# A change to a kernel

A Trainium2 kernel in raw Bass. Each change is traced through the code before it is run; then its result is given, and at the end why.

## The inputs

The reference program's inputs, by name, type and shape:

~~~text
x: float32 [3125, 32]
src: int32 [100000]
dst: int32 [100000]
edge_attr_3: float32 [100000, 3]
L0_gnn_w: float32 [4, 32, 32]
L0_gnn_fc_w: float32 [1, 64]
L0_gnn_fc_b: float32 [1]
L0_gnn_bias: float32 [32]
L1_gnn_Wq: float32 [32, 32]
L1_gnn_Wk: float32 [32, 32]
L1_gnn_Wv: float32 [32, 32]
L1_gnn_Wo: float32 [32, 32]
L2_gnn_W1: float32 [64, 32, 32]
L2_gnn_R1: float32 [32, 32]
L2_gnn_b1: float32 [32]
L2_gnn_g1: float32 [32]
L2_gnn_be1: float32 [32]
L2_gnn_W2: float32 [64, 32, 32]
L2_gnn_R2: float32 [32, 32]
L2_gnn_b2: float32 [32]
L2_gnn_g2: float32 [32]
L2_gnn_be2: float32 [32]
L2_gnn_W3: float32 [64, 32, 32]
L2_gnn_R3: float32 [32, 32]
L2_gnn_b3: float32 [32]
L2_gnn_g3: float32 [32]
L2_gnn_be3: float32 [32]
L3_gnn_Wq: float32 [4, 32, 32]
L3_gnn_Wk: float32 [4, 32, 32]
L3_gnn_Wv: float32 [4, 32, 32]
L3_gnn_Wout: float32 [32, 32]
~~~

## The kernel

This version passes the check below. Parts that the changes do not touch are left out, as marked.

~~~python
import concourse.bass as bass
from concourse import mybir
from contextlib import ExitStack
FP = mybir.dt.float32
BF = mybir.dt.bfloat16
I32 = mybir.dt.int32
U8 = mybir.dt.uint8
ALU = mybir.AluOpType
ACT = mybir.ActivationFunctionType
AX = mybir.AxisListType
P = 128
NODES = 3125
EDGES = 100000
F = 32
H = 4
NT = (NODES + P - 1) // P
# ... lines 17 to 21 left out
R = 8
MAXBLOCKS = (EDGES + R * NODES) // R
G = (MAXBLOCKS + P - 1) // P
NB = G * P
# ... lines 26 to 30 left out
class Chain:
    def __init__(self, eng, sem):
        self.eng, self.sem, self.n = eng, sem, 0
    def __call__(self, ins):
        ins.then_inc(self.sem, 1)
        self.n += 1
        self.eng.wait_ge(self.sem, self.n)
    def add(self, ins):
        ins.then_inc(self.sem, 1)
        self.n += 1
    def sync(self):
        self.eng.wait_ge(self.sem, self.n)
def build(nc, A, out, D, upto=99):
    ctx = ExitStack()
    with ctx:
        def sb(name, shape, dt=FP):
            return ctx.enter_context(nc.sbuf_tensor(name, shape, dt))
        def sem(name):
            return ctx.enter_context(nc.semaphore(name))
        bank = [ctx.enter_context(nc.psum_tensor(f"bank{i}", [P, 512], FP)) for i in range(8)]
        ident = sb("ident", [P, P])
        identb = sb("identb", [P, P], BF)
        iota_i = sb("iota_i", [P, P], I32)
        iota_b = sb("iota_b", [P, P], BF)
        below = sb("below", [P, P])
        above = sb("above", [P, P])
# ... lines 57 to 60 left out
        def carve(n, dt=FP, parts=P):
            k = n if dt in (FP, I32) else (n + 1) // 2
# ... lines 63 to 65 left out
        key_i = [carve(ET, I32, EP) for _ in range(2)]
# ... lines 67 to 70 left out
        tmp_i = carve(ET, I32, EP)
# ... lines 72 to 74 left out
        def carve2(n, dt=FP, parts=P):
            k = n if dt in (FP, I32) else (n + 1) // 2
# ... lines 77 to 90 left out
        pos_st = [sb(f"pos_st{u}", [EP, 2, EB], I32) for u in range(2)]
# ... lines 92 to 95 left out
        nblk_i = sb("nblk_i", [P, NT], I32)
        start = [sb(f"start{k}", [P, NT]) for k in range(2)]
        start_i = [sb(f"start_i{k}", [P, NT], I32) for k in range(2)]
        last_i = [sb(f"last_i{k}", [P, NT], I32) for k in range(2)]
        tot = sb("tot", [P, NT])
        zero = sb("zero", [P, 512])
# ... lines 102 to 104 left out
        s_load = sem("s_load"); s_const = sem("s_const"); s_pool = sem("s_pool")
        s_dve = sem("s_dve"); s_gate = sem("s_gate")
        s_fill = sem("s_fill"); s_filled = sem("s_filled"); s_keys = sem("s_keys")
        s_oh = sem("s_oh"); s_hist = sem("s_hist"); s_histall = sem("s_histall")
        s_nblk = sem("s_nblk"); s_prefix = sem("s_prefix"); s_start = sem("s_start")
        s_base0 = sem("s_base0"); s_flag = sem("s_flag")
        s_oh2 = sem("s_oh2"); s_T = sem("s_T"); s_ohT = sem("s_ohT"); s_key = sem("s_key")
        s_cp = [sem(f"s_cp{k}") for k in range(2)]; s_acc = [sem(f"s_acc{k}") for k in range(2)]
        s_look = sem("s_look"); s_rank = sem("s_rank"); s_pick = sem("s_pick"); s_bl = sem("s_bl"); s_pay = sem("s_pay")
        s_pos = sem("s_pos"); s_sc = [sem(f"s_sc{u}") for u in range(2)]
# ... lines 115 to 123 left out
        comb = sb("comb", [P, G * 32])
        fill0 = comb[:, 0:1024]
        lnm = sb("lnm", [P, NT])
# ... lines 127 to 145 stand in the diff
        w3 = sb("w3", [F, 3, H * F]); w3T = sb("w3T", [F, 3, H * F]); wout = sb("wout", [F, F])
        wqk = sb("wqk", [F, H * F]); wvo = sb("wvo", [F, H * F]); wvocat = sb("wvocat", [P, F])
        cw = sb("cw", [P, 16, F]); cr = sb("cr", [F, 3, F]); cb = sb("cb", [F, 9])
        sel = sb("sel", [H, 2, P]); sel_i = sb("sel_i", [H, 2, P], I32)
        mask = sb("mask", [P, P // R, 16]); mask_i = comb[:, 1024:1024 + 2 * P].bitcast(I32).rearrange("p (b k) -> p b k", b=P // R)
        prt_i = sb("prt_i", [P, 1], I32); prt_f = sb("prt_f", [P, 1])
# ... lines 152 to 167 left out
        m12 = [fill_all[:, u * 2048:(u + 1) * 2048].rearrange("p (j c) -> p j c", j=R) for u in range(2)]
# ... lines 169 to 174 left out
        bn = sb("bn", [F, 8])
        NW = 26
        s_slread = sem("s_slread"); s_yn = sem("s_yn")
# ... lines 178 to 184 stand in the diff
        s_tp = sem("s_tp"); s_tc = sem("s_tc"); s_tabr = sem("s_tabr"); s_tabw = sem("s_tabw")
        s_stage = sem("s_stage"); s_rows = [[sem(f"s_rows{l}_{u}") for u in range(2)] for l in range(6)]
        s_prod = sem("s_prod"); s_raw = sem("s_raw"); s_scored = sem("s_scored"); s_bmax = sem("s_bmax"); s_dif = sem("s_dif")
        s_exp = sem("s_exp"); s_ev = sem("s_ev"); s_den = sem("s_den"); s_wv = sem("s_wv"); s_part = sem("s_part")
        s_partT = sem("s_partT"); s_penr = sem("s_penr"); s_carry = sem("s_carry"); s_runmax = sem("s_runmax")
        s_dd = sem("s_dd"); s_ww = sem("s_ww"); s_w0 = sem("s_w0"); s_wx = sem("s_wx"); s_wE = sem("s_wE")
        s_den1 = sem("s_den1"); s_denS = sem("s_denS"); s_num1 = sem("s_num1"); s_numS = sem("s_numS")
        s_back = sem("s_back"); s_outst = sem("s_outst"); s_outw = [sem(f"s_outw{u}") for u in range(2)]
        s_comb = sem("s_comb"); s_norm = sem("s_norm"); s_aT = sem("s_aT"); s_aTc = sem("s_aTc"); s_fin = sem("s_fin")
        s_xb = sem("s_xb"); s_b12 = sem("s_b12"); s_m12 = sem("s_m12"); s_tb = sem("s_tb"); s_tsb = sem("s_tsb")
        s_msg = sem("s_msg"); s_agg = sem("s_agg"); s_y = sem("s_y"); s_yc = sem("s_yc"); s_bnv = sem("s_bnv"); s_bns = sem("s_bns")
        s_xT = sem("s_xT"); s_xTp = sem("s_xTp"); s_cw = sem("s_cw"); s_cwuse = sem("s_cwuse"); s_xout = sem("s_xout"); s_done = sem("s_done")
        CH = [(c, min(4, NT - c)) for c in range(0, NT, 4)]
        NCH = len(CH)
        ATT = {0: 0, 1: 1, 5: 2}
        CONV = {2: 0, 3: 1, 4: 2}
        TABF = {0: 36, 1: 64, 2: F, 3: F, 4: F, 5: F}
# ... lines 202 to 207 stand in the diff
            body(0, 0, 0)
            with eng.Fori(0, (G - 1) // 2) as i:
                body(2 * i + 1, 1, i)
                body(2 * i + 2, 0, i + 1)
        def batches(eng, body):
            body(0, 0)
            body(1, 1)
            with eng.Fori(1, SORTS // 2) as i:
# ... lines 216 to 219 left out
        def _(sp):
            n = 0
            for k, name in enumerate(("src", "dst")):
                sp.dma_start(key_i[k], A[name].rearrange("(p t) -> p t", p=EP)).then_inc(s_load, 16)
            with nc.allow_non_contiguous_dma(reason="single columns of a few small vectors"):
                W = []
                W.append(sp.dma_start(x[:, 0:NT - 1, :], A["x"][0:(NT - 1) * P, :].rearrange("(t p) f -> p t f", p=P)))
                W.append(sp.dma_start(w0[:, :, :], A["L0_gnn_w"].rearrange("h f o -> f h o")))
                W.append(sp.dma_start(w0cat[:, :], A["L0_gnn_w"].rearrange("h f o -> (h f) o")))
                W.append(sp.dma_start(fcw[:, :, :], A["L0_gnn_fc_w"].rearrange("a (s o) -> a s o", s=2).to_broadcast([F, 2, F])))
                W.append(sp.dma_start(fcb[:, :], A["L0_gnn_fc_b"].rearrange("(a b) -> a b", b=1).to_broadcast([P, 1])))
                W.append(sp.dma_start(bias0[:, :], A["L0_gnn_bias"].rearrange("(a b) -> a b", a=1).to_broadcast([P, F])))
                for i, name in enumerate(("Wk", "Wv", "Wq")):
                    W.append(sp.dma_start(wkvq[:, i * F:(i + 1) * F], A["L1_gnn_" + name]))
                W.append(sp.dma_start(wo[:, :], A["L1_gnn_Wo"]))
                for i, name in enumerate(("Wq", "Wk", "Wv")):
                    W.append(sp.dma_start(w3[:, i, :].rearrange("f (h o) -> f h o", h=H), A["L3_gnn_" + name].rearrange("h f o -> f h o")))
                W.append(sp.dma_start(wout[:, :], A["L3_gnn_Wout"]))
                for i in range(3):
                    W.append(sp.dma_start(cr[:, i, :], A[f"L2_gnn_R{i + 1}"]))
                    for j, name in enumerate(("b", "g", "be")):
                        W.append(sp.dma_start(cb[:, 3 * i + j:3 * i + j + 1], A[f"L2_gnn_{name}{i + 1}"].rearrange("(c a) -> c a", a=1)))
# ... lines 242 to 245 left out
                sp.dma_start(x[0:LASTN, NT - 1, :], A["x"][(NT - 1) * P:NODES, :]).then_inc(s_xl, 16)
            sp.dma_start(attr, A["edge_attr_3"].rearrange("(p t) c -> p (t c)", p=EP)).then_inc(s_load, 16)
            sp.wait_ge(s_fill, 4)
            sp.dma_start(D["slots0"].rearrange("(g c) a -> g (c a)", g=G), comb[0:G, 0:1024]).then_inc(s_filled, 16)
            sp.dma_start(D["slots1"].rearrange("(g c) a -> g (c a)", g=G), fill[0:G, :, :].rearrange("p c a -> p (c a)")).then_inc(s_filled, 16)
            for k in range(2):
                sp.dma_start(D[f"flags{k}"].rearrange("(g c) a -> g (c a)", g=G), zero[0:G, 0:P]).then_inc(s_filled, 16)
# ... lines 253 to 255 left out
            def load_groups(k):
                sp.dma_start(flg[:, :], D[f"flags{k}"].rearrange("(g p) a -> g (p a)", p=P)).then_inc(s_slots, 16)
                w = 4 if k else 1
                sp.dma_start(comb[:, 0:G * R * w].rearrange("p (g c) -> p g c", g=G),
# ... lines 260 to 269 stand in the diff
                rowsrc = (tab[:, 0:NT * f].rearrange("p (t c) -> p t c", c=f) if l in (0, 1) else h[:, :, :])
                sp.dma_start(D[f"tab{l}"][0:NT * P, :].rearrange("(t p) c -> p t c", p=P), rowsrc).then_inc(s_tabw, 16)
# ... lines 272 to 278 stand in the diff
                src = out_st if l in ATT else cout
                def store(g, u, o):
# ... lines 281 to 287 stand in the diff
            for l in range(LAYERS):
                if l < 2:
                    if l:
                        sp.wait_ge(s_done, 1)
                    load_groups(l)
                if l in CONV:
# ... lines 294 to 299 stand in the diff
            sp.dma_start(out[0:(NT - 1) * P, :].rearrange("(t p) f -> p t f", p=P), x[:, 0:NT - 1, :]).then_inc(s_xout, 16)
            sp.dma_start(out[(NT - 1) * P:NODES, :], x[0:LASTN, NT - 1, :]).then_inc(s_xout, 16)
            sp.wait_ge(s_xout, 32)
        @block.gpsimd
        def _(pool):
            c = Chain(pool, s_pool)
            c.add(nc.gpsimd.memset(ident[:, :], 0.0))
            c.add(nc.gpsimd.memset(below[:, :], 1.0))
            c.add(nc.gpsimd.memset(above[:, :], 1.0))
            c.add(nc.gpsimd.memset(ones[:, :], 1.0))
            c(nc.gpsimd.iota(iota_i[:, :], pattern=[[1, P]], base=0, channel_multiplier=0))
            nc.gpsimd.affine_select(out=ident[:, :], in_=ident[:, :], compare_op=ALU.not_equal, fill=1.0, base=0,
# ... lines 312 to 314 left out
            nc.gpsimd.affine_select(out=above[:, :], in_=above[:, :], compare_op=ALU.is_gt, fill=0.0, base=0,
# ... lines 316 to 320 left out
            nc.gpsimd.iota(prt_i[:, :], pattern=[[0, 1]], base=0, channel_multiplier=1).then_inc(s_const, 1)
# ... lines 322 to 331 left out
            for k in range(2):
                for t in range(NT):
                    n = P if t < NT - 1 else LASTN
                    pool.indirect_dma_start(
                        out=D[f"flags{k}"], out_offset=bass.IndirectOffsetOnAxis(ap=start_i[k][0:n, t:t + 1], axis=0),
                        in_=ones[0:n, 0:1], in_offset=None).then_inc(s_flag, 16)
            def scatter(g, u):
                gates[0] = g
                gate((s_pos, g + 1))
                for j in range(EB):
                    pool.indirect_dma_start(
                        out=D["slots1"], out_offset=bass.IndirectOffsetOnAxis(ap=pos_st[u][:, 1, j:j + 1], axis=0),
                        in_=pay_st[u][:, j, :], in_offset=None).then_inc(s_sc[u], 16)
                    pool.indirect_dma_start(
# ... lines 346 to 369 stand in the diff
                if l == 1:
                    pool.wait_ge(s_slread, 1)
                w = PF[l] + H if l in ATT else F
                for t in range(NT):
                    pool.indirect_dma_start(
                        out=comb[:, t * w:(t + 1) * w], out_offset=None, in_=D[f"blk{l}"],
                        in_offset=bass.IndirectOffsetOnAxis(ap=last_i[0 if l == 0 else 1][:, t:t + 1], axis=0)).then_inc(s_comb, 16)
        @block.vector
        def _(dve):
# ... lines 379 to 383 left out
            v.memset(zero[:, :], 0.0).then_inc(s_fill, 1)
            dve.wait_ge(s_const, 8)
            c.add(v.tensor_copy(identb[:, :], ident[:, :]))
            c.add(v.tensor_copy(iota_b[:, :], iota_i[:, :]))
            c(v.memset(onesb[:, :], 1.0))
            v.memset(x[:, NT - 1, :], 0.0).then_inc(s_xpad, 1)
            c.add(v.memset(eps[:, :], EPS))
# ... lines 391 to 396 stand in the diff
            dve.wait_ge(s_w, 16 * NW)
            for i in range(2):
                c(v.tensor_tensor(wtmp[:, :, :], w0[:, :, :], fcw[:, i:i + 1, :].to_broadcast([F, H, F]), ALU.mult))
# ... lines 400 to 411 left out
            def onehots(g, u, done):
                for k in range(2):
                    v.tensor_tensor(ohlo[k][u], iota_b[0:EP, None, :].to_broadcast([EP, EB, P]),
                                    lo_b[k][:, bass.ds(g * EB, EB)].unsqueeze(2).to_broadcast([EP, EB, P]),
                                    ALU.is_equal).then_inc(done, 1)
                    v.tensor_tensor(ohhi[k][u], iota_b[0:EP, None, 0:NT].to_broadcast([EP, EB, NT]),
                                    hi_b[k][:, bass.ds(g * EB, EB)].unsqueeze(2).to_broadcast([EP, EB, NT]),
                                    ALU.is_equal).then_inc(done, 1)
            def count(g, u):
                if not (isinstance(g, int) and g < 2):
# ... lines 422 to 425 left out
            for k in range(2):
# ... lines 427 to 435 left out
                c(v.tensor_tensor(start[k][:, :], start[k][:, :], tot[:, :], ALU.subtract))
# ... lines 437 to 443 left out
            def columns(g, u):
                onehots(g, u, s_oh2)
                for k in range(2):
                    v.tensor_copy(lo_st[u][:, k, :], lo_b[k][:, bass.ds(g * EB, EB)]).then_inc(s_oh2, 1)
                    v.tensor_scalar(hi_st[u][:, k, :], hi_b[k][:, bass.ds(g * EB, EB)], 128.0, None, ALU.mult).then_inc(s_oh2, 1)
                    v.tensor_copy(keys_st[u][:, k, :], key_f[k][:, bass.ds(g * EB, EB)]).then_inc(s_oh2, 1)
            def positions(g, u):
                dve.wait_ge(s_key, g + 1)
                for k in range(2):
                    for j in range(EB):
                        v.scalar_tensor_tensor(junk[:, k * EB + j, :], keyrow[k][j], keys_st[u][:, k, j:j + 1],
                                               below[0:EP, 0:EP], ALU.is_equal, ALU.mult,
# ... lines 456 to 463 left out
                if not (isinstance(g, int) and g < 2):
                    dve.wait_ge(s_sc[u], (g - u) * (EB * 16))
                v.tensor_copy(pay_st[u][:, :, :], payload[:, bass.ds(g * EB, EB), :]).then_inc(s_pay, 1)
                v.tensor_copy(srt_st[u][:, :], key_f[1][:, bass.ds(g * EB, EB)]).then_inc(s_pay, 1)
# ... lines 468 to 475 left out
            with dve.Fori(1, SORTS // 2) as i:
# ... lines 477 to 487 left out
            c(v.reciprocal(rcnt[:, :], rcnt[:, :]))
            dve.wait_ge(s_xl, 16)
# ... lines 490 to 501 stand in the diff
                c(v.tensor_scalar(valid[:, :, :], slot, float(DUMMY), None, ALU.is_lt))
                c(v.tensor_scalar(pen[:, :, :], valid[:, :, :], -1.0, BIG, ALU.add, ALU.mult))
                if k:
                    for n, (j, fld) in enumerate((j, fld) for j in range(R) for fld in range(4)):
                        dve.wait_ge(s_slT, n + 1)
                        dst = idx_c[:, 0:G, j] if fld == 0 else attr_c[:, fld - 1, :, j]
                        v.tensor_copy(dst, bank[4 + n % 2][:, 0:G]).then_inc(s_slc, 1)
                    dve.wait_ge(s_slc, 32)
# ... lines 510 to 515 left out
                        for kk in range(4):
                            c(v.tensor_scalar(line, a, -1.0, 1.0 + kk, ALU.mult, ALU.add))
                            c(v.scalar_tensor_tensor(hats[:, :, d, kk], a, 1.0 - kk, line, ALU.add, ALU.min))
# ... lines 519 to 525 stand in the diff
                c(v.tensor_reduce(lnm[:, :], x[:, :, :], AX.X, ALU.add))
                c(v.tensor_scalar(lnm[:, :], lnm[:, :], 1.0 / F, None, ALU.mult))
                c(v.tensor_tensor(cx, x[:, :, :], lnm[:, :].unsqueeze(2).to_broadcast([P, NT, F]), ALU.subtract))
# ... lines 529 to 533 left out
                c(v.tensor_tensor(cx, cx, lns[:, :].unsqueeze(2).to_broadcast([P, NT, F]), ALU.mult))
# ... lines 535 to 540 left out
            def node_tables(l):
                a, f, q, w = ATT[l], TABF[l], QF[l], WAYS[l]
# ... lines 543 to 557 left out
                        v.tensor_copy(qt[:, t:t + m, F:], ps[:, :, F:]).then_inc(s_tc, 1)
                dve.wait_ge(s_tc, 2 * NCH * (a + 1))
                c.sync()
# ... lines 561 to 571 stand in the diff
                    dve.wait_ge(s_stage, l * (G + 2))
                for u in range(2):
                    stage(l, u, u)
# ... lines 575 to 582 stand in the diff
                        v.scalar_tensor_tensor(sc_[:, :, :], dif[:, :, :], 0.2, dif[:, :, :], ALU.mult, ALU.max).then_inc(s_raw, 1)
                    elif l == 1:
                        pr = prod[:, 0:R * F].rearrange("p (r c) -> p r c", c=F)
                        v.tensor_tensor(pr, X[:, :, 0:F], Q.unsqueeze(1).to_broadcast([P, R, F]), ALU.mult).then_inc(s_prod, 1)
                        dve.wait_ge(s_prod, n)
                        v.tensor_reduce(sc_[:, :, :].rearrange("p r h -> p (r h)"), prod[:, 0:R * F].rearrange("p (a c) -> p a c", c=F // H), AX.X, ALU.add).then_inc(s_raw, 1)
                    else:
                        pr = prod[:, :].rearrange("p (r h c) -> p r h c", h=H, c=F)
                        v.tensor_tensor(pr, X.unsqueeze(2).to_broadcast([P, R, H, F]),
                                        Q.rearrange("p (h c) -> p h c", h=H).unsqueeze(1).to_broadcast([P, R, H, F]), ALU.mult).then_inc(s_prod, 1)
# ... lines 593 to 595 left out
                    v.tensor_tensor(sc_[:, :, :], sc_[:, :, :], pen[:, bass.ds(g, 1), :].rearrange("p a r -> p (a r)").unsqueeze(2).to_broadcast([P, R, H]), ALU.add).then_inc(s_scored, 1)
                    dve.wait_ge(s_scored, n)
                    if not (isinstance(g, int) and g == 0 and a == 0):
# ... lines 599 to 601 left out
                    v.tensor_tensor(dif[:, :, :], sc_[:, :, :], stat[:, H:2 * H].unsqueeze(1).to_broadcast([P, R, H]), ALU.subtract).then_inc(s_dif, 1)
                def weigh(g, u):
                    n = a * G + g + 1
                    dve.wait_ge(s_exp, n)
                    v.tensor_tensor(ex[:, :, :], ex[:, :, :], valid[:, bass.ds(g, 1), :].rearrange("p a r -> p (a r)").unsqueeze(2).to_broadcast([P, R, H]), ALU.mult).then_inc(s_ev, 1)
                    dve.wait_ge(s_ev, n)
                    v.tensor_reduce(stat[:, 0:H], ex[:, :, :].rearrange("p r h -> p h r"), AX.X, ALU.add).then_inc(s_den, 1)
                def sums(g, u):
                    n = a * G + g + 1
                    X = rows[u][:, 0:R * f].rearrange("p (r c) -> p r c", c=f)
                    if l == 1:
                        pr = prod[:, 0:R * F].rearrange("p (r h c) -> p r h c", h=H, c=F // H)
                        v.tensor_tensor(pr, X[:, :, F:2 * F].rearrange("p r (h c) -> p r h c", h=H),
                                        ex[:, :, :].unsqueeze(3).to_broadcast([P, R, H, F // H]), ALU.mult).then_inc(s_wv, 1)
                        dve.wait_ge(s_wv, n)
                        v.tensor_reduce(part[:, 0:F], prod[:, 0:R * F].rearrange("p (r c) -> p c r", c=F), AX.X, ALU.add).then_inc(s_part, 1)
                    else:
                        pr = prod[:, :].rearrange("p (r h c) -> p r h c", h=H, c=F)
                        v.tensor_tensor(pr, X[:, :, 0:F].unsqueeze(2).to_broadcast([P, R, H, F]),
                                        ex[:, :, :].unsqueeze(3).to_broadcast([P, R, H, F]), ALU.mult).then_inc(s_wv, 1)
# ... lines 622 to 625 left out
                def carry_max(g):
                    n = a * G + g + 1
                    sm = same[0:H, bass.ds(g * P, P)]
# ... lines 629 to 635 left out
                    v.tensor_tensor(dd[:, 0, :], bank[1][0:H, P:2 * P], runmax[:, 1:P + 1], ALU.subtract).then_inc(s_dd, 1)
                    v.tensor_tensor(dd[:, 1, :], runmax[:, 0:P], runmax[:, 1:P + 1], ALU.subtract).then_inc(s_dd, 1)
                    dve.wait_ge(s_dd, 3 * n - 1)
                    v.tensor_scalar(dd[:, 1, :], dd[:, 1, :], 0.0, None, ALU.min).then_inc(s_dd, 1)
                def carry_den(g, u):
                    n = a * G + g + 1
                    sm = same[0:H, bass.ds(g * P, P)]
# ... lines 643 to 656 left out
                def body(g, u, o):
                    scores(g, u, o)
                    carry_max(g - 1)
                    weigh(g, u)
                    carry_den(g - 1, 1 - u)
                    sums(g, u)
                    carry_num(g - 1, 1 - u)
# ... lines 664 to 672 left out
            def attention_nodes(l):
# ... lines 674 to 680 left out
                for hh in range(H):
                    m = pf // H
                    v.tensor_tensor(cm[:, :, hh * m:(hh + 1) * m], cm[:, :, hh * m:(hh + 1) * m],
                                    cm[:, :, pf + hh:pf + hh + 1].to_broadcast([P, NT, m]), ALU.mult).then_inc(s_norm, 1)
# ... lines 685 to 689 left out
                if l == 0:
                    v.tensor_tensor(x[:, :, :], x[:, :, :], bias0[:, None, :].to_broadcast([P, NT, F]), ALU.add).then_inc(s_done, 1)
# ... lines 692 to 694 left out
            def convolution(l):
                q = CONV[l]
                dve.wait_ge(s_stage, l * (G + 2))
# ... lines 698 to 700 left out
                def body(g, u, o):
                    n = q * G + g + 1
                    X = rows[u][:, 0:R * F].rearrange("p (j c) -> p j c", c=F)
                    hat = hats[:, bass.ds(g * R, R), :, :]
                    if not (isinstance(g, int) and g < 2 and q == 0):
                        dve.wait_ge(s_tb, n - 2)
                    v.tensor_tensor(b12[:, :, :].rearrange("p j (b a) -> p j b a", b=4),
                                    hat[:, :, 2, :].unsqueeze(3).to_broadcast([P, R, 4, 4]),
                                    hat[:, :, 1, :].unsqueeze(2).to_broadcast([P, R, 4, 4]), ALU.mult).then_inc(s_b12, 1)
                    dve.wait_ge(s_b12, n)
                    v.tensor_tensor(m12[u].rearrange("p j (b k) -> p j b k", k=16), b12[:, :, :].unsqueeze(2).to_broadcast([P, R, P // R, 16]),
                                    mask[:, :, :].unsqueeze(1).to_broadcast([P, R, P // R, 16]), ALU.mult).then_inc(s_m12, 1)
                    dve.wait_ge(s_rows[l][u], (o + 1) * (R * 16))
                    v.tensor_tensor(xb[u], X.unsqueeze(2).to_broadcast([P, R, 4, F]),
                                    hat[:, :, 0, :].unsqueeze(3).to_broadcast([P, R, 4, F]), ALU.mult).then_inc(s_xb, 1)
                    dve.wait_ge(s_xb, n)
                    stage(l, g + 2, u)
                    if not (isinstance(g, int) and g < 2):
                        scan(g - 2, u)
                def scan(g, u):
                    n = q * G + g + 1
                    dve.wait_ge(s_msg, n)
# ... lines 723 to 736 left out
            def conv_nodes(l):
# ... lines 738 to 741 left out
                v.tensor_tensor(cm, cm, rcnt[:, :].unsqueeze(2).to_broadcast([P, NT, F]), ALU.mult).then_inc(s_yn, 1)
# ... lines 743 to 752 left out
                v.tensor_scalar(var, var, 1.0 / NODES, None, ALU.mult).then_inc(s_bnv, 1)
# ... lines 754 to 765 left out
            for l in range(LAYERS):
# ... lines 767 to 772 left out
                if l in ATT:
# ... lines 774 to 780 left out
        def _(pe):
            mm = nc.tensor.matmul
            pe.wait_ge(s_fill, 4)
            for k in range(2):
                mm(hist[k], zero[:, 0:P], zero[:, 0:NT], start=True, stop=False)
            def count(g, u):
                pe.wait_ge(s_oh, 4 * g + 4)
                for k in range(2):
                    for j in range(EB):
                        last = mm(hist[k], ohlo[k][u][:, j, :], ohhi[k][u][:, j, :], start=False, stop=False)
                last.then_inc(s_hist, 1)
            batches(pe, count)
            for k in range(2):
                mm(hist[k], zero[:, 0:P], zero[:, 0:NT], start=False, stop=True).then_inc(s_histall, 1)
            for k in range(2):
# ... lines 796 to 798 left out
                mm(bank[3][:, 0:NT], above[:, :], nblk[k][:, :], start=True, stop=True)
                mm(bank[3][:, NT:2 * NT], ones[:, :], nblk[k][:, :], start=True, stop=True).then_inc(s_prefix, 1)
            pe.wait_ge(s_start, 2)
            for k in range(2):
                mm(hist[k], ident[:, :], start[k][:, :], start=True, stop=True).then_inc(s_acc[k], 1)
            def rank(g, u):
                first = isinstance(g, int) and g == 0
                pe.wait_ge(s_oh2, 10 * g + 10)
                for k in range(2):
                    if k or not first:
# ... lines 809 to 812 left out
                for j in range(EB):
                    for k in range(2):
                        pe.wait_ge(s_cp[k], EB * g + j + 1)
                        mm(hist[k], ohlo[k][u][:, j, :], ohhi[k][u][:, j, :], start=False, stop=True,
                           skip_group_check=True).then_inc(s_acc[k], 1)
                if not first:
                    pe.wait_ge(s_pick, 2 * g)
                for k in range(2):
                    pe.wait_ge(s_ohT, 2 * g + k + 1)
                    for j in range(EB):
                        last = mm(look[k][:, j, :], ohloT[k][:, j, :], base_sb[k][:, j, :], start=True, stop=True)
                    last.then_inc(s_look, 1)
                if not first:
                    pe.wait_ge(s_rank, 16 * g)
                for k in range(2):
                    for j in range(EB):
                        lo = lo_st[u][:, k, j:j + 1].to_broadcast([EP, EP])
                        hi = hi_st[u][:, k, j:j + 1].to_broadcast([EP, EP])
                        mm(keyrow[k][j], lo, identb[0:EP, 0:EP], start=True, stop=False)
                        last = mm(keyrow[k][j], hi, identb[0:EP, 0:EP], start=False, stop=True)
                last.then_inc(s_key, 1)
            batches(pe, rank)
            tr = nc.tensor.transpose
            def bank_ours(i):
                mm(bank[i][0:F, 0:1], zero[:, 0:F], zero[:, 0:1], start=True, stop=True)
            pe.wait_ge(s_wT, 3)
            pe.wait_ge(s_rank, 16 * SORTS)
            for hh in range(H):
                one = slice(hh * F, (hh + 1) * F)
                mm(bank[3][0:F, hh * F:(hh + 1) * F], w3T[:, 0, one], w3T[:, 1, one], start=True, stop=True)
                last = mm(bank[3][0:F, P + hh * F:P + (hh + 1) * F], w3T[:, 2, one], wout[:, :], start=True, stop=True)
            last.then_inc(s_wp, 1)
            def prepare(k):
# ... lines 846 to 854 stand in the diff
                        if n >= 2:
                            pe.wait_ge(s_slc, n - 1)
                        view = fill_all[0:G, j * 512:(j + 1) * 512].rearrange("g (s c) -> g s c", c=4)
                        tr(bank[4 + n % 2][:, 0:G], view[:, :, fld], ident[0:G, 0:G]).then_inc(s_slT, 1)
            def h_transposed(n):
                pe.wait_ge(s_h, n + 1)
                for i, (t, m) in enumerate(CH):
                    if i >= 2:
                        pe.wait_ge(s_hTc, NCH * n + i - 1)
                    for k in range(m):
                        last = tr(bank[4 + i % 2][0:F, k * P:(k + 1) * P], h[:, t + k, :], ident[:, :])
                    last.then_inc(s_hTp, 1)
            def node_tables(l):
                a, w = ATT[l], WAYS[l]
                wt = {0: wa, 1: wkvq, 5: wqk}[l]
                pe.wait_ge(s_hTc, NCH * ((0, 1, 2, 5).index(l) + 1))
                for i, (t, m) in enumerate(CH):
                    if i >= 2:
                        pe.wait_ge(s_tc, 2 * NCH * a + 2 * (i - 1))
                    for k in range(m):
                        last = mm(bank[6 + i % 2][:, k * w:(k + 1) * w], hT[:, (t + k) * P:(t + k + 1) * P], wt[:, :], start=True, stop=True)
# ... lines 876 to 881 stand in the diff
                    pe.wait_ge(s_part, n)
                    tr(bank[0][0:pf, 0:P], part[:, 0:pf], ident[:, :])
                    tr(bank[1][0:H, 0:P], stat[:, 0:H], ident[:, :])
                    tr(bank[1][0:H, P:2 * P], stat[:, H:2 * H], ident[:, :]).then_inc(s_partT, 1)
                def outward(g, u):
                    n = a * G + g + 1
                    pe.wait_ge(s_w0, n)
                    mm(bank[2][:, 0:2 * P], sel[:, 0 if pf == P else 1, :], ww[:, :, :].rearrange("p a b -> p (a b)"),
# ... lines 890 to 892 left out
                    if not (isinstance(g, int) and g == 0):
                        pe.wait_ge(s_outst, l * G + g)
                    if pf < P:
# ... lines 896 to 910 stand in the diff
                w = pf + H
                wt = {0: w0cat, 1: wo, 5: wvocat}[l]
                cm = comb[:, 0:NT * w].rearrange("p (t c) -> p t c", c=w)
                pe.wait_ge(s_norm, 4 * (a + 1))
                pe.wait_ge(s_vod, 64)
                def products(i):
                    t, m = CH[i]
                    pe.wait_ge(s_aTc, NCH * a + i + 1)
                    for k in range(m):
                        n = t + k
                        last = mm(bank[6 + n // 16][:, (n % 16) * F:(n % 16 + 1) * F], aT[i % 2][0:pf, k * P:(k + 1) * P], wt[:, :], start=True, stop=True)
                    return last
                for i, (t, m) in enumerate(CH):
                    for k in range(m):
                        last = tr(bank[4 + i % 2][0:pf, k * P:(k + 1) * P], cm[:, t + k, 0:pf], ident[:, :])
# ... lines 926 to 929 left out
            def convolution(l):
                q = CONV[l]
                pe.wait_ge(s_cw, 16 * (q + 1))
                def outer(g, u):
# ... lines 934 to 936 left out
                    if not (isinstance(g, int) and g == 0):
                        pe.wait_ge(s_tsb, n - 1)
                    for j in range(R):
                        last = mm(bank[4 + j // 2][:, (j % 2) * 2 * P:(j % 2 + 1) * 2 * P], xb[u][:, j, :, :].rearrange("p k c -> p (k c)"),
                                  m12[u][:, j, :], start=True, stop=True)
                    last.then_inc(s_tb, 1)
                def weights(g, u):
                    n = q * G + g + 1
                    pe.wait_ge(s_tsb, n)
                    if not (isinstance(g, int) and g == 0):
                        pe.wait_ge(s_agg, n - 1)
                    for k in range(16):
                        last = mm(bank[2][0:F, 0:P], cw[:, k, :], tsb[u][:, k, :], start=(k == 0), stop=(k == 15))
                    last.then_inc(s_msg, 1)
                def back(g, u):
                    n = q * G + g + 1
                    pe.wait_ge(s_agg, n)
                    if not (isinstance(g, int) and g == 0):
                        pe.wait_ge(s_outst, l * G + g)
                    bank_ours(3)
                    tr(bank[3][:, 0:F], aggS[u][:, :], ident[0:F, 0:F]).then_inc(s_back, 1)
                def body(g, u, o):
                    outer(g, u)
                    if not (isinstance(g, int) and g == 0):
                        weights(g - 1, 1 - u)
                        if not (isinstance(g, int) and g == 1):
                            back(g - 2, u)
# ... lines 964 to 966 left out
                with pe.Fori(1, (G - 1) // 2) as i:
# ... lines 968 to 972 left out
            def conv_nodes(l):
# ... lines 974 to 976 left out
                for i, (t, m) in enumerate(CH):
                    if i >= 2:
                        pe.wait_ge(s_yc, NCH * q + i - 1)
                    last = mm(bank[4 + i % 2][0:F, 0:m * P], cr[:, q, :], hT[:, t * P:(t + m) * P], start=True, stop=False)
                    for k in range(m):
                        last = mm(bank[4 + i % 2][0:F, k * P:(k + 1) * P], cm[:, t + k, :], ident[:, :], start=False, stop=(k == m - 1))
                    last.then_inc(s_y, 1)
                pe.wait_ge(s_xT, q + 1)
                for i, (t, m) in enumerate(((0, 16), (16, NT - 16))):
                    for k in range(m):
                        last = tr(bank[6 + i][:, k * F:(k + 1) * F], hT[:, (t + k) * P:(t + k + 1) * P], ident[0:F, 0:F])
# ... lines 988 to 1003 left out
        def _(act):
            def rank(g, u):
                first = isinstance(g, int) and g == 0
# ... lines 1007 to 1021 left out
            def attention(l):
# ... lines 1023 to 1035 left out
                def outs(g, u, o):
                    act.wait_ge(s_back, l * G + g + 1)
                    if not (isinstance(g, int) and g < 2):
                        act.wait_ge(s_outw[u], 16 * (per(u) * l + o))
                    elif l:
                        act.wait_ge(s_outw[u], 16 * per(u) * l)
                    cp(out_st[u][:, 0:pf + H], bank[3][:, 0:pf + H], ACT.Copy).then_inc(s_outst, 1)
                def body(g, u, o):
                    exps(g)
                    carries(g - 1)
                    outs(g - 2, u, o - 1)
                    spread(g - 1)
# ... lines 1048 to 1053 left out
                with act.Fori(2, (G - 1) // 2) as i:
# ... lines 1055 to 1061 left out
            def attention_nodes(l):
                a, pf = ATT[l], PF[l]
# ... lines 1064 to 1066 left out
            def convolution(l):
                q = CONV[l]
                def body(g, u, o):
                    n = q * G + g + 1
                    act.wait_ge(s_tb, n)
                    if not (isinstance(g, int) and g < 2):
                        act.wait_ge(s_msg, n - 2)
                    view = tsb[u].rearrange("p k n -> p n k")
                    for b in range(4):
                        last = cp(view[:, 32 * b:32 * b + 32, :], bank[4 + b][:, :].rearrange("p (n k) -> p n k", k=16), ACT.Copy)
                    last.then_inc(s_tsb, 1)
                    if not (isinstance(g, int) and g < 2):
                        outs(g - 2, u, o - 1)
                def outs(g, u, o):
                    act.wait_ge(s_back, l * G + g + 1)
                    if isinstance(g, int) and g < 2:
                        act.wait_ge(s_outw[u], 16 * per(u) * l)
                    else:
                        act.wait_ge(s_outw[u], 16 * (per(u) * l + o))
# ... lines 1086 to 1090 left out
                with act.Fori(2, (G - 1) // 2) as i:
# ... lines 1092 to 1104 left out
            for l in range(LAYERS):
                if l in (0, 1, 2, 5):
                    layernorm((0, 1, 2, 5).index(l))
                if l in ATT:
# ... lines 1109 to 1113 left out
LAYERS = 6
_NAMES = ["x", "src", "dst", "edge_attr_3"]
_SCRATCH = {
# ... lines 1117 to 1123 stand in the diff
    import numpy as np
    import concourse.bacc as bacc
    from concourse.bass_utils import run_bass_kernel_spmd as run
    nc = bacc.Bacc("TRN2", target_bir_lowering=False, num_devices=1)
    arrays, A = {}, {}
    for n, v in inputs.items():
        a = np.ascontiguousarray(v)
        arrays["in_" + n] = a
        A[n] = nc.dram_tensor("in_" + n, a.shape, mybir.dt.from_np(a.dtype), kind="ExternalInput").ap()
# ... lines 1133 to 1138 stand in the diff
~~~

## The check

Each version is built for the chip and then run in the instruction-level simulator with its race detector on. The run must end, and the outputs must be finite and agree with the reference within bounds. A version can fail by a data race, a semaphore race, a deadlock, NaN or inf, wrong values, a read of memory that it has not written, or a refusal by the build. The simulator fills memory that was never written with NaN and refuses most reads of bytes that still belong to an earlier tile.

## Change 1, to the kernel above

~~~diff
--- before.py
+++ after.py
@@ -127,19 +127,24 @@
         lns = sb("lns", [P, NT])
         rcnt = sb("rcnt", [P, NT])
         eps = sb("eps", [P, 1])
-        idx_a = sb("idx_a", [P, G + 2, R + 1], I32)
+        idx_a = sb("idx_a", [P, G + 2, R], I32)
         idx_c = sb("idx_c", [P, G + 2, R], I32)
         valid = sb("valid", [P, G, R])
         pen = sb("pen", [P, G, R])
         same = sb("same", [F, NB], U8)
-        idx_st = [sb(f"idx_st{u}", [P, R + 1], I32) for u in range(2)]
+        idx_st = [sb(f"idx_st{u}", [P, R], I32) for u in range(2)]
         rows = [sb(f"rows{u}", [P, R * 64]) for u in range(2)]
-        qrow = [sb(f"qrow{u}", [P, P]) for u in range(2)]
+        window = [sb(f"window{u}", [P, P]) for u in range(2)]
+        spread_q = [sb(f"spread_q{u}", [P, P]) for u in range(2)]
+        loc_g = sb("loc_g", [G, P], U8)
+        first_i = sb("first_i", [G, 1], I32)
+        part_f = sb("part_f", [P, 1])
         flg = sb("flg", [G, P])
         cum = sb("cum", [G, P])
-        nodeid = sb("nodeid", [G, P])
+        starts_g = sb("starts_g", [G, 1])
         same_g = sb("same_g", [G, P], U8)
         fill_all = fill[:, :, :].rearrange("p c a -> p (c a)")
+        loc = fill_all.bitcast(U8)[:, 0:(G + 2) * P]
         w0 = sb("w0", [F, H, F]); w0cat = sb("w0cat", [P, F]); fcw = sb("fcw", [F, 2, F]); fcb = sb("fcb", [P, 1])
         bias0 = sb("bias0", [P, F]); wa = sb("wa", [F, 2 * H]); wtmp = sb("wtmp", [F, H, F])
         wkvq = sb("wkvq", [F, 3 * F]); wo = sb("wo", [F, F])
@@ -178,7 +183,7 @@
         done_of = {0: 1, 1: 2, 4: 3, 5: 4}
         s_xpad = sem("s_xpad"); s_xl = sem("s_xl")
         s_w = sem("s_w"); s_sel = sem("s_sel"); s_prep = sem("s_prep"); s_off = sem("s_off"); s_nid = sem("s_nid")
-        s_nidT = sem("s_nidT"); s_same = sem("s_same"); s_samew = sem("s_samew"); s_samer = sem("s_samer"); s_slots = sem("s_slots")
+        s_first = sem("s_first"); s_win = [sem(f"s_win{u}") for u in range(2)]; s_E = sem("s_E"); s_q = sem("s_q"); s_same = sem("s_same"); s_samew = sem("s_samew"); s_samer = sem("s_samer"); s_slots = sem("s_slots")
         s_wT = sem("s_wT"); s_wp = sem("s_wp"); s_vo = sem("s_vo"); s_vod = sem("s_vod")
         s_slT = sem("s_slT"); s_slc = sem("s_slc")
         s_var = sem("s_var"); s_std = sem("s_std"); s_h = sem("s_h"); s_hTp = sem("s_hTp"); s_hTc = sem("s_hTc")
@@ -202,6 +207,7 @@
         QF = {0: H, 1: F, 5: H * F}
         PF = {0: P, 1: F, 5: P}
         WAYS = {0: 2 * H, 1: 3 * F, 5: H * F}
+        tabw = {l: sum(64 if m in ATT else 32 for m in range(l + 1)) for l in range(LAYERS)}
         def per(u):
             return G // 2 + (1 - u)
         def groups(eng, body):
@@ -260,10 +266,18 @@
                              D[f"slots{k}"].rearrange("(g p r) a -> p g (r a)", p=P, r=R)).then_inc(s_slots, 16)
                 if k:
                     sp.dma_start(fill_all[0:G, :], D["slots1"].rearrange("(g c) a -> g (c a)", g=G)).then_inc(s_slots, 16)
-                sp.wait_ge(s_same, k + 1)
+                sp.wait_ge(s_same, 2 * (k + 1))
                 sp.dma_start(D[f"same{k}"].rearrange("(g p) -> g p", p=P), same_g[:, :]).then_inc(s_samew, 16)
-                sp.wait_ge(s_samew, 16 * (k + 1))
+                sp.dma_start(D[f"loc{k}"].rearrange("(g p) -> g p", p=P), loc_g[:, :]).then_inc(s_samew, 16)
+                sp.wait_ge(s_nid, k + 1)
+                sp.dma_start(D[f"first{k}"].rearrange("(g a) -> g a", a=1), first_i[:, :]).then_inc(s_samew, 16)
+                sp.wait_ge(s_samew, 48 * (k + 1))
                 sp.dma_start(same[:, :], D[f"same{k}"].rearrange("(a n) -> a n", a=1).to_broadcast([F, NB])).then_inc(s_samer, 16)
+                if k:
+                    sp.wait_ge(s_slc, 32)
+                load_loc(k)
+            def load_loc(k):
+                sp.dma_start(loc[:, 0:NB], D[f"loc{k}"].rearrange("(a n) -> a n", a=1).to_broadcast([P, NB])).then_inc(s_samer, 16)
             def tables(l):
                 sp.wait_ge(s_tabr, l + 1)
                 f = TABF[l]
@@ -272,7 +286,8 @@
                 sp.dma_start(D[f"tab{l}"][NT * P:NT * P + 1, :], zero[0:1, 0:f]).then_inc(s_tabw, 16)
                 if l in QF:
                     q = QF[l]
-                    sp.dma_start(D[f"q{l}"].rearrange("(t p) c -> p t c", p=P),
+                    sp.dma_start(D[f"q{l}"][NT * P:, :], zero[:, 0:q]).then_inc(s_tabw, 16)
+                    sp.dma_start(D[f"q{l}"][0:NT * P, :].rearrange("(t p) c -> p t c", p=P),
                                  wide[:, 0:NT * q].rearrange("p (t c) -> p t c", c=q)).then_inc(s_tabw, 16)
             def blocks_out(l):
                 w = PF[l] + H if l in ATT else F
@@ -281,7 +296,27 @@
                     sp.wait_ge(s_outst, l * G + g + 1)
                     sp.dma_start(D[f"blk{l}"].rearrange("(g p) c -> g p c", p=P)[bass.ds(g, 1), :, :].rearrange("a p c -> (a p) c"),
                                  src[u][:, 0:w]).then_inc(s_outw[u], 16)
-                groups(sp, store)
+                def fetch(g, u, o):
+                    k = 0 if l == 0 else 1
+                    if not (isinstance(g, int) and g < 2):
+                        sp.wait_ge(s_q, ATT[l] * G + g - 1)
+                    n0 = sp.value_load(D[f"first{k}"].rearrange("(a g) -> a g", a=1)[:, bass.ds(g, 1)], min_val=0, max_val=NODES - 1)
+                    sp.dma_start(window[u][:, 0:QF[l]], D[f"q{l}"][bass.ds(n0, P), :]).then_inc(s_win[u], 16)
+                if l not in ATT:
+                    groups(sp, store)
+                    return
+                sp.wait_ge(s_tabw, tabw[l])
+                fetch(0, 0, 0)
+                fetch(1, 1, 0)
+                store(0, 0, 0)
+                with sp.Fori(1, (G - 1) // 2) as i:
+                    fetch(2 * i, 0, i)
+                    store(2 * i - 1, 1, i - 1)
+                    fetch(2 * i + 1, 1, i)
+                    store(2 * i, 0, i)
+                fetch(G - 1, 0, (G - 1) // 2)
+                store(G - 2, 1, (G - 3) // 2)
+                store(G - 1, 0, (G - 1) // 2)
             sp.wait_ge(s_vo, 1)
             for hh in range(H):
                 sp.dma_start(wvocat[hh * F:(hh + 1) * F, :], wvo[:, hh * F:(hh + 1) * F]).then_inc(s_vod, 16)
@@ -294,6 +329,9 @@
                     if CONV[l]:
                         sp.wait_ge(s_msg, CONV[l] * G)
                     sp.dma_start(cw[:, :, :], A[f"L2_gnn_W{CONV[l] + 1}"].rearrange("(k q) c o -> (q c) k o", q=4)).then_inc(s_cw, 16)
+                if l == 5:
+                    sp.wait_ge(s_msg, 3 * G)
+                    load_loc(1)
                 tables(l)
                 blocks_out(l)
             sp.wait_ge(s_done, LAYERS if LAYERS < 3 else max(2, LAYERS - 2))
@@ -346,24 +384,18 @@
                         out=D["slots0"], out_offset=bass.IndirectOffsetOnAxis(ap=pos_st[u][:, 0, j:j + 1], axis=0),
                         in_=srt_st[u][:, j:j + 1], in_offset=None).then_inc(s_sc[u], 16)
             batches(pool, scatter)
-            tabw = 0
             for l in range(LAYERS):
-                tabw += 48 if l in ATT else 32
                 def gather(g, u, o):
                     gates[0] = SORTS + l * G + g
                     need = [(s_stage, l * (G + 2) + g + 1)]
                     if isinstance(g, int) and g == 0:
-                        need.append((s_tabw, tabw))
+                        need.append((s_tabw, tabw[l]))
                     gate(*need)
                     f = TABF[l]
                     for r in range(R):
                         pool.indirect_dma_start(
                             out=rows[u][:, r * f:(r + 1) * f], out_offset=None, in_=D[f"tab{l}"],
                             in_offset=bass.IndirectOffsetOnAxis(ap=idx_st[u][:, r:r + 1], axis=0)).then_inc(s_rows[l][u], 16)
-                    if l in QF:
-                        pool.indirect_dma_start(
-                            out=qrow[u][:, 0:QF[l]], out_offset=None, in_=D[f"q{l}"],
-                            in_offset=bass.IndirectOffsetOnAxis(ap=idx_st[u][:, R:R + 1], axis=0)).then_inc(s_rows[l][u], 16)
                 groups(pool, gather)
                 pool.wait_ge(s_outw[0], 16 * (G // 2 + 1) * (l + 1))
                 pool.wait_ge(s_outw[1], 16 * (G // 2) * (l + 1))
@@ -391,6 +423,7 @@
             c.add(v.memset(idx_a[:, G:G + 2, :], 0))
             c(v.memset(idx_c[:, G:G + 2, :], 0))
             c.add(v.tensor_single_scalar(sel[:, :, :], sel_i[:, :, :], 0.0, op=ALU.is_equal))
+            c(v.tensor_copy(part_f[:, :], prt_i[:, :]))
             c(v.tensor_single_scalar(prt_i[:, :], prt_i[:, :], R.bit_length() - 1, op=ALU.arith_shift_right))
             c(v.tensor_copy(prt_f[:, :], prt_i[:, :]))
             c(v.tensor_scalar(mask[:, :, :], mask_i, prt_f[:, 0:1], None, ALU.is_equal))
@@ -490,12 +523,11 @@
             def prepare(k):
                 dve.wait_ge(s_slots, 32 if k == 0 else 80)
                 c(v.tensor_tensor_scan(cum[:, :], ones[0:G, :], flg[:, :], 0.0, ALU.mult, ALU.add))
+                v.tensor_copy(starts_g[:, :], cum[:, P - 1:P]).then_inc(s_prep, 1)
                 v.tensor_scalar(same_g[:, :], flg[:, :], -1.0, 1.0, ALU.mult, ALU.add).then_inc(s_same, 1)
-                v.tensor_copy(nodeid[:, 0:1], cum[:, P - 1:P]).then_inc(s_prep, 1)
+                v.tensor_scalar(loc_g[:, :], cum[:, :], cum[:, 0:1], None, ALU.subtract).then_inc(s_same, 1)
                 dve.wait_ge(s_off, k + 1)
-                v.tensor_scalar(nodeid[:, :], cum[:, :], bank[3][0:G, 0:1], -1.0, ALU.add, ALU.add).then_inc(s_nid, 1)
-                dve.wait_ge(s_nidT, k + 1)
-                c.add(v.tensor_copy(idx_a[:, 0:G, R], bank[3][:, 0:G]))
+                v.tensor_scalar(first_i[:, :], cum[:, 0:1], bank[3][0:G, 0:1], -1.0, ALU.add, ALU.add).then_inc(s_nid, 1)
                 w = 4 if k else 1
                 slot = comb[:, 0:G * R * w].rearrange("p (g r c) -> p g r c", r=R, c=w)[:, :, :, 0]
                 c.add(v.tensor_copy(idx_a[:, 0:G, 0:R], slot))
@@ -519,7 +551,7 @@
                     hf = work[:, 0:G * R * 12]
                     v.tensor_scalar(hf, hf, 0.0, None, ALU.max).then_inc(s_slread, 1)
                     dve.wait_ge(s_slread, 1)
-                dve.wait_ge(s_samer, 16 * (k + 1))
+                dve.wait_ge(s_samer, 32 * (k + 1))
             def layernorm(n):
                 cx = comb[:, 0:NT * F].rearrange("p (t f) -> p t f", f=F)
                 sq = wide[:, 0:NT * F].rearrange("p (t f) -> p t f", f=F)
@@ -561,11 +593,16 @@
                 v.memset(runmax[:, P:P + 1], -BIG).then_inc(s_tabr, 1)
             def stage(l, g, u):
                 base = l * (G + 2)
-                src, n = (idx_a, R + 1) if l in ATT else (idx_c, R)
-                v.tensor_copy(idx_st[u][:, 0:n], src[:, bass.ds(g, 1), :].rearrange("p a c -> p (a c)")).then_inc(s_stage, 1)
+                src = idx_a if l in ATT else idx_c
+                if l in ATT:
+                    v.tensor_scalar(spread_q[u][:, :], loc[:, bass.ds(g * P, P)], part_f[:, 0:1], None, ALU.is_equal).then_inc(s_E, 1)
+                v.tensor_copy(idx_st[u][:, :], src[:, bass.ds(g, 1), :].rearrange("p a c -> p (a c)")).then_inc(s_stage, 1)
             def attention(l):
                 a, f, q, pf = ATT[l], TABF[l], QF[l], PF[l]
                 dve.wait_ge(s_tabr, l + 1)
+                if l == 5:
+                    dve.wait_ge(s_samer, 80)
+                c.add(v.memset(loc[:, NB:], 0))
                 c.add(v.memset(numS[1][:, P - 1:P], 0.0))
                 c(v.memset(denS[1][:, P - 1:P], 0.0))
                 if l:
@@ -575,8 +612,9 @@
                 def scores(g, u, o):
                     n = a * G + g + 1
                     X = rows[u][:, 0:R * f].rearrange("p (r c) -> p r c", c=f)
-                    Q = qrow[u][:, 0:q]
-                    dve.wait_ge(s_rows[l][u], (o + 1) * ((R + 1) * 16))
+                    Q = bank[4 + u][:, 0:q]
+                    dve.wait_ge(s_q, n)
+                    dve.wait_ge(s_rows[l][u], (o + 1) * (R * 16))
                     if l == 0:
                         v.tensor_tensor(dif[:, :, :], X[:, :, F:F + H], Q.unsqueeze(1).to_broadcast([P, R, H]), ALU.add).then_inc(s_prod, 1)
                         dve.wait_ge(s_prod, n)
@@ -846,9 +884,7 @@
                 pe.wait_ge(s_prep, k + 1)
                 if k == 0:
                     pe.wait_ge(s_vo, 1)
-                mm(bank[3][0:G, 0:1], above[0:G, 0:G], nodeid[:, 0:1], start=True, stop=True).then_inc(s_off, 1)
-                pe.wait_ge(s_nid, k + 1)
-                tr(bank[3][:, 0:G], nodeid[:, :], ident[0:G, 0:G]).then_inc(s_nidT, 1)
+                mm(bank[3][0:G, 0:1], above[0:G, 0:G], starts_g[:, :], start=True, stop=True).then_inc(s_off, 1)
                 if k:
                     pe.wait_ge(s_slots, 80)
                     for n, (j, fld) in enumerate((j, fld) for j in range(R) for fld in range(4)):
@@ -876,6 +912,10 @@
                     last.then_inc(s_tp, 1)
             def attention(l):
                 a, pf = ATT[l], PF[l]
+                def query(g, u, o):
+                    pe.wait_ge(s_win[u], 16 * (a * per(u) + o + 1))
+                    pe.wait_ge(s_E, a * (G + 2) + g + 1)
+                    mm(bank[4 + u][:, 0:QF[l]], spread_q[u][:, :], window[u][:, 0:QF[l]], start=True, stop=True).then_inc(s_q, 1)
                 def inward(g):
                     n = a * G + g + 1
                     pe.wait_ge(s_den, n)
@@ -896,15 +936,17 @@
                         bank_ours(3)
                     tr(bank[3][:, 0:pf], numS[u][0:pf, :], ident[0:pf, 0:pf])
                     tr(bank[3][:, pf:pf + H], denS[u][:, :], ident[0:H, 0:H]).then_inc(s_back, 1)
-                def body(g, u):
+                def body(g, u, o):
+                    query(g, u, o)
                     outward(g - 1, 1 - u)
                     inward(g)
+                query(0, 0, 0)
                 inward(0)
-                body(1, 1)
-                body(2, 0)
+                body(1, 1, 0)
+                body(2, 0, 1)
                 with pe.Fori(1, (G - 1) // 2) as i:
-                    body(2 * i + 1, 1)
-                    body(2 * i + 2, 0)
+                    body(2 * i + 1, 1, i)
+                    body(2 * i + 2, 0, i + 1)
                 outward(G - 1, 0)
             def attention_nodes(l):
                 a, pf = ATT[l], PF[l]
@@ -1117,7 +1159,7 @@
     "slots0": (NB * R, 1), "slots1": (NB * R, 4), "flags0": (NB, 1), "flags1": (NB, 1),
     "tab0": (DUMMY + 1, 36), "tab1": (DUMMY + 1, 64), "tab2": (DUMMY + 1, F), "tab3": (DUMMY + 1, F),
     "tab4": (DUMMY + 1, F), "tab5": (DUMMY + 1, F),
-    "q0": (NT * P, H), "q1": (NT * P, F), "q5": (NT * P, P),
+    "q0": ((NT + 1) * P, H), "q1": ((NT + 1) * P, F), "q5": ((NT + 1) * P, P),
     "blk0": (NB, P + H), "blk1": (NB, F + H), "blk2": (NB, F), "blk3": (NB, F), "blk4": (NB, F), "blk5": (NB, P + H),
 }
 def kernel(**inputs):
@@ -1133,6 +1175,8 @@
     D = {n: nc.dram_tensor("d_" + n, s, FP, kind="Internal").ap() for n, s in _SCRATCH.items()}
     for k in range(2):
         D[f"same{k}"] = nc.dram_tensor(f"d_same{k}", (NB,), U8, kind="Internal").ap()
+        D[f"loc{k}"] = nc.dram_tensor(f"d_loc{k}", (NB,), U8, kind="Internal").ap()
+        D[f"first{k}"] = nc.dram_tensor(f"d_first{k}", (G,), I32, kind="Internal").ap()
     o = nc.dram_tensor("out", (NODES, F), FP, kind="ExternalOutput").ap()
     build(nc, A, o, D)
     return run(nc, [arrays], core_ids=[0]).results[0]["out"]
~~~

### Trace

**Step 1. The hunks, in order.**
- Buffers: `idx_a` and `idx_st` lose a column, and `qrow` and `nodeid` go. `window`, `spread_q`, `loc_g`, `first_i`, `part_f` and `starts_g` arrive. `loc` is a U8 view of `fill_all`.
- Semaphores: `s_nidT` goes; `s_first`, `s_win[2]`, `s_E` and `s_q` arrive.
- `tabw` becomes a dict of running totals.
- `load_groups`: `loc_g` and `first_i` go to DRAM, `s_samew` reaches 48 per k, and `load_loc` is added.
- `tables`: one more DMA zeroes the tail of `q{l}`.
- `blocks_out`: `fetch` is added and interleaved with `store` on SP.
- Layer loop: `loc` is reloaded at l == 5.
- Pool: the query gather is removed.
- DVE: `part_f`, `prepare`, `stage`, the `loc` memset and `scores` (Q now read from `bank[4 + u]`).
- PE: the transpose goes, `query` is added, and `body` takes `o`.
- DRAM: `q*` grows by 128 rows; `loc{k}` and `first{k}` are new.

**Step 2. Sizes.** MAXBLOCKS = 125000 // 8 = 15625, so G = 123, NB = 15744 and NT = 25. `loc` needs 125·128 = 16000 bytes. `m12` already reaches column 4096 of `fill_all`, which is 16384 bytes, so the view fits. Buffer growth is small: 1024 bytes of `spread_q` and a few small tiles against the removed columns and `nodeid`.

**Step 3. Is the one-hot query right?** `loc_g` is `cum` minus `cum[:, 0:1]`, so it starts at 0 and stays at or below 127. `first_i` is the node of the group's first block. `spread_q[m, p]` is 1 where loc of block p equals m, and the matmul gives `lhsT.T @ rhs`, so row p receives `window[loc[p]]`. The largest window starts at row 3124 and ends at 3251; `q` has 26·128 = 3328 rows, and the last 128 are zeroed by `zero[:, 0:q]`. Values and bounds close. `part_f` copies `prt_i` before the in-place shift, and the Chain call waits between them.

**Step 4. Semaphore totals.** In layer 0 `tables` issues the table rows, the zero row, the q tail and the q body: 4·16 = 64, matching `64 if m in ATT`. `s_samew` gets three increments of 16 per k, hence 48. `s_samer` gets 32 per k, then a fifth DMA gives the 80 awaited at l == 5. `s_same` gets two per `prepare`. All agree.

**Step 5. Can `loc` be overwritten while in use?** `load_loc(1)` follows `sp.wait_ge(s_slc, 32)`, after all 32 transposes out of `fill_all` have been copied. The layer 5 reload follows `sp.wait_ge(s_msg, 3 * G)`; each message follows the `outer` product that reads `m12`. The reads of layer 0 precede `s_done`, on which SP waits before `load_groups(1)`. No overlap shows here.

**Step 6. Can PE overwrite `bank[4 + u]` or DVE overwrite `spread_q[u]` too early?** `scores(g)` waits for `s_q` before it reads Q. `stage` for g + 2 sits in lines left out; for `rows[u]` to be reusable it would belong after `sums(g)`. `s_E` counts G + 2 per attention layer, and `query` awaits `a * (G + 2) + g + 1`, which is consistent. The exact placement is not printed, so nothing further is claimed.

**Step 7. Does the SP order feed the queries in time?** Before the loop SP issues
`fetch(0, 0, 0)`, `fetch(1, 1, 0)`, `store(0, 0, 0)`, and the first trip begins with `fetch(2 * i, 0, i)`, that is, fetch(2). SP executes its waits in program order, so fetch(2) is issued only after `store(0)` has passed `sp.wait_ge(s_outst, l * G + g + 1)`. In layer 0 that is `s_outst` ≥ 1.

What raises `s_outst` to 1? In an attention layer it is ACT's copy in `outs`: `cp(out_st[u]...).then_inc(s_outst, 1)`. ACT's body is
`exps(g)`, `carries(g - 1)`, `outs(g - 2, u, o - 1)`, `spread(g - 1)`.
So outs(0) belongs to body g = 2 and stands after exps(2). ACT's queue is strict FIFO, per the Trainium skill's page on TensorE, and its waits stand in the same stream.

**Step 8. What does exps(2) need?** Its own lines are left out, but it feeds `s_exp` for group 2 from `dif`, which `scores(2)` writes with `s_dif`. `scores(2)` now begins with `dve.wait_ge(s_q, n)`, n = 3 in layer 0. The third `s_q` increment comes from query(2) on PE, which starts with `pe.wait_ge(s_win[u], 16 * (a * per(u) + o + 1))`: u = 0, o = 1, so `s_win[0]` ≥ 32. fetch(0) gives 16; only fetch(2) gives the rest.

The circle is: fetch(2) after store(0); store(0) needs outs(0); outs(0) stands after exps(2); exps(2) needs scores(2); scores(2) needs query(2); query(2) needs fetch(2).

**Step 9. Could the hidden ACT prologue break it?** Lines 1048 to 1053 could emit outs(0) early, so the steady loop is also run. ACT's loop begins at i = 2 over the printed body; assume trips of odd and even groups as in PE's `body(2 * i + 1, ...)`. Take g = 6: outs(4) follows exps(6). On SP, trip i = 2 ends with `store(2 * i, 0, i)` = store(4), and trip i = 3 begins with fetch(6). fetch(6) needs store(4), store(4) needs outs(4), and outs(4) follows exps(6), which needs fetch(6). The same holds for odd groups: store(3) precedes fetch(5), and outs(3) follows exps(5). Thus fetch(g) always follows store(g − 2), while ACT delivers that store only after exps(g).

**Step 10. Did the earlier form have this edge?** The query row came through Pool's gather, released by `s_stage`, independent of `store` on SP. The removed gather took its supply off a queue that never waited for outputs. The new supply shares SP with the stores and runs only two groups ahead, one less than ACT's lag demands.

**Step 11. Remaining places.** `fetch(g)` waits `a * G + g - 1` on `s_q`, which protects `window[u]` from query g − 2. PE places query(g) after outward(g − 2) and inward(g − 1), which wait for nothing of group g or later, so PE adds no earlier block. `first{k}` is loaded after the `s_samew` wait. The builder's acceptance of `value_load` from DRAM cannot be settled from the printed lines.

**Step 12. Weighing.** Values, counts and reuse hold in the printed lines. The circle of steps 7 to 9 depends on no timing and is met in layer 0, at group 2, or by group 5 if the prologue differs. The forecast is a hang, with SP waiting on `s_outst`, PE on `s_win[0]`, DVE on `s_q` and ACT inside `exps`. A build refusal over an operand remains a smaller possibility.

Verdict before the run: it deadlocks (chance of passing: 5 in 100).

### Result

The version deadlocked.

~~~text
DeadlockException: Deadlock detected!
simulate(): machine quiescent with 14 timeline(s) still parked — deadlock:
  Core 0: DVE waits for PE, PE waits for SP, SP waits for ACT, ACT waits for DVE.
  The program has branches, so an instruction said to be still to come may never run.
  Core 0: DVE is stuck at I-7258 (FusedRegOps, just before kernel.py:619): s_q (Sem145) is 2 and must be >= 3. PE I-4879 (Matmult, kernel.py:918) would add 1, but comes 1 instruction after I-4878, where PE is stuck; 12 more instruc
~~~

## Trying a fix

Steps 7 and 8 found it: DVE holds at `s_q` 2 of 3, and PE's I-4879 would add the third behind I-4878, most likely query(2)'s wait on `s_win[0]`. SP must issue each fetch(g) before store(g - 2).

~~~diff
--- before.py
+++ after.py
@@ -309,11 +309,11 @@
                 fetch(0, 0, 0)
                 fetch(1, 1, 0)
-                store(0, 0, 0)
                 with sp.Fori(1, (G - 1) // 2) as i:
                     fetch(2 * i, 0, i)
+                    store(2 * i - 2, 0, i - 1)
+                    fetch(2 * i + 1, 1, i)
                     store(2 * i - 1, 1, i - 1)
-                    fetch(2 * i + 1, 1, i)
-                    store(2 * i, 0, i)
                 fetch(G - 1, 0, (G - 1) // 2)
+                store(G - 3, 0, (G - 3) // 2)
                 store(G - 2, 1, (G - 3) // 2)
                 store(G - 1, 0, (G - 1) // 2)
~~~

Now fetch(g) follows store(g - 3), whose outs(g - 3) needs only exps(g - 1), so the circle opens. The loop stores groups 0 to 119 and the tail 120 to 122, each once. Window reuse still waits on `s_q`, and `out_st` reuse on `s_outw`. What remains is a fault in left-out lines or one the early hang hid, such as a race on `loc`, which weighs moderately. Chance of passing: 83 in 100.

The patched version passed the check.

The pass confirms that fetch(g) before store(g − 2) cures the deadlock without a race in the simulator; the patched version was not run on a chip. The change is kept whole; what it gives up is that store(g − 2) now also stands behind fetch(g). The forecast's "needs only exps(g - 1)" is false: outs(g − 3) also waits for `s_back` and, before reusing `out_st`, for `s_outw`. Loop and tail were changed in one hunk and run together, so neither part is proven alone.

## Why change 1 failed

The deciding rule is that waits on one engine's stream run in program order, so a load placed behind a store inherits whatever that store waits for. Before the change Pool's gather brought the query row, released by `s_stage`, and SP's stores could lag as far as ACT needed. A chip would hang too, as the waits can never be met; not run.

The trace in hindsight. Steps 7 and 8 decided it. Step 10 is false: "a queue that never waited for outputs". Pool did wait on `s_outw[0]` and `s_outw[1]`, but only after each layer's `groups(pool, gather)`, so no gather waited for a store of its own layer there. ACT's prologue and the body of `exps` were left out; step 8 inferred the link from exps to scores, and step 9's trips were assumed. The message supports step 8's link by its ACT-to-DVE edge; the hang came at group 2, so it does not test step 9's trips. The placement of `stage` in step 6 also rested on left-out lines. The doubt of step 11 about `value_load` is settled for the builder: the version was built and simulated, and the patched version passed with that line where it was.

To carry over. When an input load moves onto a queue that also issues output stores, compare how many groups ahead the loads run with how many groups the consumer lags before it releases a store, and trace the first load that follows a store round all the engines.
